# A change to a kernel

A Trainium2 kernel in raw Bass. Each change is traced through the code before it is run; then its result is given, and at the end why.

## The inputs

The reference program's inputs, by name, type and shape:

~~~text
x: float32 [64, 32, 256]
cond_2048: float32 [64, 256]
L0_cond_ada_w: float32 [256, 1536]
L0_cond_ada_b: float32 [1536]
L0_cond_qkv_w: float32 [256, 6144]
L0_cond_qkv_b: float32 [6144]
L0_cond_out_w: float32 [2048, 256]
L0_cond_out_b: float32 [256]
L0_cond_ffn_w1: float32 [256, 1024]
L0_cond_ffn_b1: float32 [1024]
L0_cond_ffn_w2: float32 [1024, 256]
L0_cond_ffn_b2: float32 [256]
L1_cond_W_ih: float32 [256, 768]
L1_cond_W_hh: float32 [256, 768]
L1_cond_b_ih: float32 [768]
L1_cond_b_hh: float32 [768]
L2_cond_rms_weight: float32 [256]
L2_cond_Wk: float32 [256, 256]
L2_cond_Wo: float32 [256, 256]
L2_cond_ln_gamma: float32 [256]
L2_cond_ln_beta: float32 [256]
L3_cond_coupling: float32 [256, 256]
L3_cond_bias: float32 [256]
~~~

## The kernel

This version passes the check below. Parts that the changes do not touch are left out, as marked.

~~~python
import numpy as np
import concourse.bass as bass
from concourse import mybir
F32 = mybir.dt.float32
F32R = mybir.dt.float32r
BF16 = mybir.dt.bfloat16
ACT = mybir.ActivationFunctionType
ALU = mybir.AluOpType
AX = mybir.AxisListType
P = 128
B, T, D = 64, 32, 256
KC = D // P
TOK = B * T
NG = 4
GT = TOK // NG
GB = B // NG
NT = GT // P
BT = P // T
HEADS, DH = 16, 128
NU = 4
HU = HEADS // NU
INNER = HEADS * DH
MLP = 4 * D
MC = MLP // P
# ... lines 25 to 31 stand in the diff
K2 = 1 - A_ * BETA
K3 = 1 - A_ * BETA * K2
K4 = 1 - 2 * A_ * BETA * K3
K5 = 1 - (A_ * BETA / 3) * (1 + 2 * K2 + 2 * K3 + K4)
W1 = (A_ * C_ / 3) * (1 - BETA * (2 * A_ - 2 * A_ ** 2 * BETA + 2 * A_ ** 3 * BETA ** 2))
W2 = (A_ * C_ / 3) * (2 - BETA * (2 * A_ - 2 * A_ ** 2 * BETA))
# ... lines 38 to 60 left out
GRU_ACT = ("r0", "z0", "zc0", "n0", "r1", "zc1", "z1", "n1")
GI_STEPS = (4, 9, 13, 18, 22, 27, 31, 36)
RK_ACT = ("V5", "th1a", "th1b", "sq1", "V4", "th2a", "th2b", "sq2", "th3a", "th3b", "sq3", "Da", "Db", "th4a", "th4b",
          "sq4", "V3")
RK_DVE = ("q", "U2", "Z2", "w1", "q2a", "q2b",
          "t3", "s1", "Z3", "w2", "q3a", "q3b",
# ... lines 67 to 80 stand in the diff
    return 1 + at(step, RK_POOL, name) - (1 if step >= 0 else 0)
def build(nc, xT, cond, ada_w, qkv_w, out_w, ffn_w1, ffn_w2, w_ih, w_hh, wk, wo, coup, vecs, out):
    from contextlib import ExitStack
    ctx = ExitStack()
    base = (nc.sbuf_base + 127) // 128 * 128
    end = nc.sbuf_usable_end
    KB = 1024
# ... lines 88 to 91 left out
    def row(at_, *tiles):
        made = []
        for name, shape, dtype in tiles:
            t, at_ = place(name, shape, dtype, at_)
            made.append(t)
        return (*made, at_)
    with ctx:
        x_all, ada, vec, cnd, ones, eps_t, gb, idle, perm = row(
# ... lines 100 to 112 left out
        sq0, xc0, sq1, xc1, x_end = row(x_off, ("sq0", [P, KC, GT], F32), ("xc0", [P, KC, GT], F32),
                                        ("sq1", [P, KC, GT], F32), ("xc1", [P, KC, GT], F32))
        x_hi, x_lo, xc, sq = (x_hi0, x_hi1), (x_lo0, x_lo1), (xc0, xc1), (sq0, sq1)
# ... lines 116 to 127 left out
        (xtb, xtb_end) = row(a_w, ("xtb", [P, KC, T + 1, B], F32))
        (xorig, fc, fsq, frs, gel, ysc, ih_raw, hh, ih_hi, ih_lo, wk_sb, wo_sb, cp, blk, blk_part, f_end) = row(
            xtb_end, ("xorig", [P, KC, TOK], F32), ("fc", [P, KC, GT], F32),
            ("fsq", [P, KC, GT], F32), ("frs", [P, GT], F32), ("gel", [P, 2, GT], F32), ("ysc", [P, KC, GT], F32),
            ("ih_raw", [P, KC, 3 * D], F32), ("hh", [P, KC, 3 * D], F32),
            ("ih_hi", [P, KC, 3 * D], F32R), ("ih_lo", [P, KC, 3 * D], F32R),
            ("wk_sb", [P, KC, D], F32), ("wo_sb", [P, KC, D], F32), ("cp", [P, KC, D], F32),
            ("blk", [P, KC, NBLK, B], F32), ("blk_part", [P, KC, B], F32))
        (y_hi, y_lo, gi, y_end) = row(
            perm, ("y_hi", [P, KC, TOK], F32R), ("y_lo", [P, KC, TOK], F32R), ("gi", [P, 6, T, B], F32))
# ... lines 138 to 145 stand in the diff
        (wqr, wo_c, wo_m, s_mx, s_rs, att, awo_sb, blk_old, s_end) = row(
            perm + 80 * KB, ("wqr", [P, KC, P], F32), ("wo_c", [P, KC, D], F32), ("wo_m", [P, KC], F32), ("s_mx", [P, 2, B], F32),
            ("s_rs", [P, NBLK * B], F32), ("att", [P, KC, B], F32), ("awo_sb", [P, KC, B], F32), ("blk_old", [P, KC, B], F32))
        keys, keys2, k_end = row(xtb_end + 24 * KB, ("keys", [P, KC, NBLK * B], F32), ("keys2", [P, KC, NBLK * B], F32))
        assert g_end <= a_w and s_end <= perm + 88 * KB and k_end <= xtb_end + 32 * KB
        RKN = ("q", "qraw", "q2", "q3", "q4", "w", "w4", "Z2", "Z3", "Z4", "E1", "U3", "U4", "V3", "V4", "m", "b4", "P", "D0", "D1", "D2", "th0", "th1")
        rk = {}
# ... lines 153 to 155 left out
        cpc, ident, db, off = row(off, ("cpc", [P, KC, D], F32), ("ident", [P, P], F32), ("db", [P, 8], F32))
        assert off <= xtb_end + 24 * KB
        ps = ctx.enter_context(nc.psum_tensor("ps", [P, 8, 512], F32))
        PJ = (0, 1)
        SB = 2
        OB = (3, 4)
        YB = (5, 6)
        TB = 7
        UP = (PJ[0], PJ[1], SB)
        ACC = (OB, YB, OB, PJ)
        def up_bank(k):
            return UP[k % 3] if k < MC * (NG - 1) else (*YB, SB)[k % 3]
        RK_PSUM = (("t3", 0, 0), ("U2", 0, 1), ("s1", 0, 2), ("s2", 0, 3),
                   ("s3", 0, 2), ("s4", 0, 3), ("qsq", 1, 0), ("V5", 6, 0))
        for n, bank, slot in RK_PSUM:
# ... lines 171 to 176 stand in the diff
        ld_x, ld_x0, ld_v, ld_ada = sem("ld_x"), sem("ld_x0"), sem("ld_v"), sem("ld_ada")
        ld_w = [sem(f"ld_w{i}") for i in range(2)]
        ld_ffn = [sem(f"ld_ffn{i}") for i in range(2)]
        ld_stage, ld_late, ld_early = sem("ld_stage"), sem("ld_late"), sem("ld_early")
        hi0, mod0, ld_ada2 = sem("hi0"), sem("mod0"), sem("ld_ada2")
        consts, ada_mm, ada_dn, w_hi0, w_rdy, pool_w, wo_rdy = (sem(n) for n in (
            "consts", "ada_mm", "ada_dn", "w_hi0", "w_rdy", "pool_w", "wo_rdy"))
        ln_pe, ln_dve, ln_act, ln_pool, x1_hi, x1_lo = (sem(n) for n in (
            "ln_pe", "ln_dve", "ln_act", "ln_pool", "x1_hi", "x1_lo"))
        proj_done, act_evac, dve_evac, scores_done, soft, exp_done = (sem(n) for n in (
            "proj_done", "act_evac", "dve_evac", "scores_done", "soft", "exp_done"))
        x_sum, sq_sum = sem("x_sum"), sem("sq_sum")
        pv_done, ohi_done, olo_done, out_done, gate_done = (sem(n) for n in (
            "pv_done", "ohi_done", "olo_done", "out_done", "gate_done"))
        l2_pe, l2_dve, l2_act, l2_pool, m_hi_s, m_lo_s, fw_1, fw_2 = (sem(n) for n in (
            "l2_pe", "l2_dve", "l2_act", "l2_pool", "m_hi_s", "m_lo_s", "fw_1", "fw_2"))
        l2_mod, acc_done, ld_xo, xo_done, new_rows, y_old_hi, y_old, gb_done = (sem(n) for n in (
            "l2_mod", "acc_done", "ld_xo", "xo_done", "new_rows", "y_old_hi", "y_old", "gb_done"))
        up_done, gel_done, glo_done, down_done, fgate, ffn_out = (sem(n) for n in (
            "up_done", "gel_done", "glo_done", "down_done", "fgate", "ffn_out"))
# ... lines 197 to 207 stand in the diff
            lo = 2 * which
            bs = bass.ds(g * GB, GB) if not isinstance(g, int) else slice(g * GB, g * GB + GB)
            if c is not None:
                return ada[:, lo + c, bs].unsqueeze(2).to_broadcast([P, GB, T])
            return ada[:, lo:lo + 2, bs].unsqueeze(3).to_broadcast([P, KC, GB, T])
# ... lines 213 to 225 left out
        def quarter(tile, j, c=None):
            rows = tile[:, :, 8 * j:8 * j + 8, :]
            return rows.rearrange("p c t b -> p c (t b)") if c is None else rows[:, c].rearrange("p t b -> p (t b)")
# ... lines 229 to 232 left out
        def start_counts(engine, name):
            for s in counts_from_one[name]:
                engine.sem_inc(s, RK_START - 2 if s is rk_dve else 1)
# ... lines 236 to 281 left out
        def _(pe):
# ... lines 283 to 485 left out
            def keep_warm(n, bank=TB):
                for _ in range(n):
                    pe.matmul(ps[:, bank, 0:P], idle[:, :], idle[:, :], start=True, stop=True)
# ... lines 489 to 537 left out
            def pool_ahead(t):
# ... lines 539 to 543 left out
                if t == 27:
                    pe.wait_ge(p_cen, 2)
# ... lines 546 to 581 left out
                recur(t)
            def keys7_mm():
                pe.wait_ge(blk7, 1)
                for c in range(KC):
                    for k in range(KC):
# ... lines 587 to 623 stand in the diff
                for c in range(KC):
                    r = pe.matmul(ps[:, VAR_BANK[j], :], ones[:, :],
                                  yt2[:, c, 8 * j:8 * j + 8, :].rearrange("p t b -> p (t b)"),
                                  start=c == 0, stop=c == KC - 1)
                r.then_inc(p_var, 1)
            def twice(ap):
                return ap.unsqueeze(1).to_broadcast([P, 2, B])
            def coupled(k, c, kk, first, last):
                th, w = rk[f"th{k % 2}"][:, kk, :], cpc[:, kk, c * P:c * P + P]
                if last:
                    return pe.matmul(ps[:, RK_BANK[k % 2][c], 0:B], w, th, start=first, stop=last)
                return pe.matmul(ps[:, RK_BANK[k % 2][c], 0:2 * B], w, twice(th), start=first, stop=last)
            def linear(k, z):
                for c in range(KC):
# ... lines 638 to 644 stand in the diff
                coupled(k, 0, 0, False, False)
                tanh_done(t, k, "b")
                coupled(k, 0, 1, False, True).then_inc(rk_pe, 1)
                coupled(k, 1, 0, False, False)
                coupled(k, 1, 1, False, True).then_inc(rk_pe, 1)
            def chunks_together(t, k):
                tanh_done(t, k, "a")
                coupled(k, 0, 0, False, False)
                coupled(k, 1, 0, False, False)
# ... lines 654 to 665 stand in the diff
                chunks_together(t, 3)
                pe.wait_ge(rk_dve, RK_START + at(t, RK_DVE, "Z4"))
                linear(4, "Z4")
                chunks_in_turn(t, 4)
        @block.scalar
        def _(act):
            def ln_square(g):
                act.wait_ge(ln_dve, 2 * g + 1)
                act.activation(sq[g % 2][:, :, :], xc[g % 2][:, :, :], ACT.Square).then_inc(ln_act, 1)
            def ln_sqrt(g):
# ... lines 676 to 680 left out
                act.activation(rs[:, :], ps[:, TB, :], ACT.Sqrt, bias=eps_t[:, 0:1]).then_inc(ln_act, 1)
            def high(g):
                act.wait_ge(ln_pool, 3 * g)
                act.activation(x_hi[g % 2][:, :, :], xc[g % 2][:, :, :], ACT.Copy).then_inc(x1_hi, 1)
            def query(n, u, h):
# ... lines 686 to 690 left out
                act.activation(qk[:, 0, h % 2, :], ps[:, PJ[0], :], ACT.Identity,
                               bias=col("qkv_b", HU * u + h)).then_inc(act_evac, 1)
            def value(n, i):
# ... lines 694 to 696 left out
                act.activation(V[:, i, :], ps[:, PJ[0], :], ACT.Copy).then_inc(act_evac, 1)
            def exp(U):
                act.wait_ge(soft, len(SOFT) * U + 2)
                act.activation(Pr[:, :, :], Pr[:, :, :], ACT.Exp, scale=DH ** -0.5).then_inc(exp_done, 1)
            def out_high(U, u, h):
                act.wait_ge(pv_done, 1 + 4 * U + h + 1)
                act.wait_ge(out_done, 1 + 4 * U + max(h - 1, 0))
                act.activation(o_hi[:, h % 2, :], ps[:, OB[h % 2], :], ACT.Identity,
                               bias=col("qkv_b", 2 * HEADS + HU * u + h)).then_inc(ohi_done, 1)
# ... lines 706 to 815 left out
            def gates_out(j, n):
                m = n if j else FIRST_GATES[n]
                act.wait_ge(gi_mm, 6 * j + n + 1)
                act.activation(gi[:, m, 8 * j:8 * j + 8, :].rearrange("p t b -> p (t b)"), ps[:, PJ[n % 2], :],
                               ACT.Identity, bias=gb[:, m:m + 1]).then_inc(gi_act, 1)
            def recur(t):
# ... lines 822 to 828 left out
                def keep_out(c):
                    act.activation(zcg[:, c, :], az[:, c, :], ACT.Sigmoid, scale=-1.0).then_inc(gru_act, 1)
                def candidate(c):
                    wait_dve(f"pre_n{c}")
                    act.activation(ng[:, c, :], pn[:, c, :], ACT.Tanh).then_inc(gru_act, 1)
# ... lines 834 to 853 left out
                if j < NG - 1:
                    for m in range((GI_STEPS[s_ - 1] if s_ else 0) // 6, GI_STEPS[s_] // 6):
                        gates_out(j + 1, m)
                if t in (29, 30):
                    c = t - 29
# ... lines 859 to 867 stand in the diff
                act.wait_ge(p_pe, at(0, POOL_PE, matmul))
# ... lines 869 to 901 stand in the diff
                for c in range(KC):
                    act.activation(rk[f"D{t % 3}"][:, c, :], xtb[:, c, min(t, T), :], ACT.Identity, scale=C_,
                                   bias=db[:, c:c + 1]).then_inc(rk_act, 1)
            def scaled(name, factor):
# ... lines 906 to 923 stand in the diff
                def tanhs(k, src, step, names):
                    for c in range(KC):
                        if step >= 0:
                            dve_done(names[c], step)
                        act.activation(rk[f"th{k % 2}"][:, c, :], rk[src][:, c, :], ACT.Tanh).then_inc(rk_act, 1)
                def square(src, factor):
# ... lines 930 to 942 stand in the diff
                tanhs(4, "q4", t, ("q4a", "q4b"))
                square("q4", C_ / 9)
                dve_done("P")
                scaled("V3", K3)
        @block.vector
        def _(dve):
# ... lines 949 to 951 left out
            dve.memset(eps_t[:, :], LN_EPS).then_inc(consts, 1)
            def ln_center(g):
# ... lines 954 to 958 left out
                dve.tensor_tensor(xc[g % 2][:, :, :], group(x_all, g),
                                  ps[:, TB, :].unsqueeze(1).to_broadcast([P, KC, GT]), ALU.subtract).then_inc(ln_dve, 1)
# ... lines 961 to 963 left out
            def low(g):
                dve.wait_ge(x1_hi, g)
                dve.tensor_tensor(x_lo[g % 2][:, :, :], xc[g % 2][:, :, :], x_hi[g % 2][:, :, :].bitcast(F32), ALU.subtract).then_inc(x1_lo, 1)
            def key(n, u, h):
# ... lines 968 to 970 left out
                dve.tensor_scalar(qk[:, 1, h % 2, :], ps[:, PJ[1], :], col("qkv_b", HEADS + HU * u + h), None,
                                  ALU.add).then_inc(dve_evac, 1)
            def value(n, i):
# ... lines 974 to 976 left out
                dve.tensor_copy(V[:, i, :], ps[:, PJ[1], :]).then_inc(dve_evac, 1)
            def out_low(U, u, h):
                dve.wait_ge(ohi_done, 4 * U + h + 1)
                dve.scalar_tensor_tensor(o_lo[:, h % 2, :], ps[:, OB[h % 2], :], col("qkv_b", 2 * HEADS + HU * u + h),
                                         o_hi[:, h % 2, :].bitcast(F32), ALU.add, ALU.subtract).then_inc(olo_done, 1)
# ... lines 982 to 1021 left out
            def l2_modulate(g, which, op, needs):
                for c in range(KC):
                    dve.wait_ge(l2_mod, at(g - 1, LN2_MOD, needs[c]))
                    rows = by_batch(fc[:, c, :])
# ... lines 1026 to 1153 left out
            for k in range(4, MC * NG):
# ... lines 1155 to 1173 left out
                if m == 7 and g == NG - 2:
                    dve.wait_ge(iw_hi, 1)
                    dve.tensor_tensor(ih_lo[:, :, :], ih_raw[:, :, :], ih_hi[:, :, :].bitcast(F32), ALU.subtract).then_inc(iw_lo, 1)
                    dve.tensor_copy(gb[:, 4:6], vec[:, VEC["b_ih"] + 4:VEC["b_ih"] + 6])
                    dve.tensor_tensor(gb[:, 0:4], vec[:, VEC["b_ih"]:VEC["b_ih"] + 4], vec[:, VEC["b_hh"]:VEC["b_hh"] + 4],
                                      ALU.add).then_inc(gb_done, 1)
            dve.wait_ge(up_done, MC * NG)
            dve.tensor_copy(ht[:, 0, :, :], cnd[:, :, :]).then_inc(h0, 1)
            def tail_gate(c, rows, n):
                dve.scalar_tensor_tensor(rows(ysc[:, c, :]), rows(ps[:, ACC[NG - 1][c], :]), col("ffn_b2", c),
                                         gate2(NG - 1, c, n), ALU.add, ALU.mult).then_inc(fgate, 1)
# ... lines 1185 to 1189 left out
            for c in range(KC):
                dve.wait_ge(fgate, KC * (NG - 1) + c + 1)
                dve.tensor_tensor(xtb[:, c, 0:8, B - GB:B].rearrange("p t b -> p b t"), first_rows(ysc[:, c, :]),
                                  first_rows(group(xorig, NG - 1, c)), ALU.add).then_inc(new_rows, 1)
# ... lines 1194 to 1199 left out
            tail_gate(1, other_rows, T - 8)
            def step(name, r):
                r.then_inc(p_dve, 1)
            def done(name):
                dve.wait_ge(p_dve, at(0, POOL_DVE, name))
# ... lines 1205 to 1211 stand in the diff
            step("wo_c", dve.tensor_tensor(wo_c[:, :, :], wo_sb[:, :, :], wo_m[:, :].unsqueeze(2).to_broadcast([P, KC, D]),
                                           ALU.subtract))
            def prepare_rk(t):
                if t == 1:
                    dve.wait_ge(ffn_out, KC * NG)
                    dve.tensor_scalar(db[:, 0:KC], vec[:, VEC["l3_bias"]:VEC["l3_bias"] + KC], C_, -C_ * SHIFT, ALU.mult,
                                      ALU.add).then_inc(db_done, 1)
# ... lines 1219 to 1221 left out
                    dve.tensor_copy(rk["qraw"][:, :, :], cnd[:, :, :])
                if t == 4:
                    dve.tensor_scalar(rk["P"][:, :, :], cnd[:, :, :], C_, -C_ * SHIFT, ALU.mult, ALU.add).then_inc(rk_dve, 1)
            def center(j, c):
                dve.wait_ge(p_mean, j + 1)
                dve.tensor_tensor(quarter(yt, j, c), quarter(xtb, j, c), ps[:, MEAN_BANK[j], :], ALU.subtract).then_inc(p_cen, 1)
            dve.wait_ge(h0, 1)
            def recur(t):
                old, new = ht[:, t % 2, :, :], ht[:, (t + 1) % 2, :, :]
                def pe_(name):
                    dve.wait_ge(gru_pe, at(t, GRU_PE, name))
                def act_(name):
                    dve.wait_ge(gru_act, at(t, GRU_ACT, name))
# ... lines 1235 to 1238 left out
                def pre_r(c):
                    pe_(f"r{c}")
                    dve.tensor_tensor(ar[:, c, :], ps[:, R_BANK[c], 0:B], gate(0, c), ALU.add).then_inc(gru_dve, 1)
                def pre_z(c):
                    pe_(f"z{c}")
                    dve.tensor_tensor(az[:, c, :], ps[:, Z_BANK[c], 0:B], gate(1, c), ALU.add).then_inc(gru_dve, 1)
                def r_hn(c):
                    pe_(f"hn{c}")
                    act_(f"r{c}")
                    dve.scalar_tensor_tensor(rn[:, c, :], ps[:, N_BANK[c], 0:B], col("b_hh", 4 + c), rg[:, c, :],
                                             ALU.add, ALU.mult).then_inc(gru_dve, 1)
                def pre_n(c):
                    mine(f"r_hn{c}")
                    dve.tensor_tensor(pn[:, c, :], rn[:, c, :], gate(2, c), ALU.add).then_inc(gru_dve, 1)
                def z_h(c):
                    act_(f"z{c}")
                    dve.tensor_tensor(zh[:, c, :], zg[:, c, :], old[:, c, :], ALU.mult).then_inc(gru_dve, 1)
                def zc_n(c):
                    act_(f"n{c}")
                    dve.tensor_tensor(zn[:, c, :], ng[:, c, :], zcg[:, c, :], ALU.mult).then_inc(gru_dve, 1)
                def state(c):
# ... lines 1260 to 1262 left out
                    dve.tensor_tensor(new[:, c, :], zn[:, c, :], zh[:, c, :], ALU.add).then_inc(gru_dve, 1)
# ... lines 1264 to 1290 left out
            dve.wait_ge(blk_done, 3 * NBLK)
            dve.wait_ge(gru_dve, len(GRU_DVE) * T)
            dve.tensor_tensor(blk[:, :, OLD, :], blk_old[:, :, :], ht[:, T % 2, :, :], ALU.add).then_inc(blk7, 1)
            spread = [P, NBLK, B]
            old, new = slice(0, OLD * B), slice(OLD * B, NBLK * B)
# ... lines 1296 to 1336 stand in the diff
                for c in range(KC):
# ... lines 1338 to 1368 stand in the diff
                def pool(name, step=t):
                    dve.wait_ge(rk_pool, rk_pool_count(step, name))
                def act_done(name):
                    dve.wait_ge(rk_act, RK_ACT_START + at(t, RK_ACT, name))
                def coupling(k, c):
                    dve.wait_ge(rk_pe, 8 * t + 2 * (k - 1) + c + 1)
                    return ps[:, RK_BANK[k % 2][c], 0:B]
                def half(name, c):
                    return rk[name][:, c, :]
                def inc(r):
                    r.then_inc(rk_dve, 1)
                if t:
                    mine("qb", t - 1)
# ... lines 1382 to 1400 stand in the diff
                act_done("sq2")
                inc(STT(r_["w"], r_["qsq"], -C_, r_["q2"], Ad, M))
                a2 = coupling(2, 0)
                mine("w2")
                inc(dve.tensor_tensor(half("q3", 0), a2, half("w", 0), Su))
# ... lines 1406 to 1421 left out
                inc(dve.tensor_scalar(r_["P"], r_["s4"], C_ * (CLAMP - SHIFT), C_ * (-CLAMP - SHIFT), ALU.min, ALU.max))
# ... lines 1423 to 1425 left out
                inc(dve.tensor_tensor(r_["E1"], r_[f"D{(t + 1) % 3}"], r_["P"], Su))
# ... lines 1427 to 1430 left out
            dve.wait_ge(rk_dve, RK_START + len(RK_DVE) * T)
            dve.tensor_scalar(r_["q"], r_["qraw"], CLAMP, -CLAMP, ALU.min, ALU.max).then_inc(rk_dve, 1)
        @block.gpsimd
        def _(pool):
            TT, TS = pool.tensor_tensor, pool.tensor_scalar
            def modulate(buf, factors, which_scale, which_shift, g, s_dve, s_pool, before=0):
                pool.wait_ge(s_dve, 2 * (g + before) + 2)
                TT(buf[:, :, :], buf[:, :, :], factors[:, :].unsqueeze(1).to_broadcast([P, KC, GT]), ALU.mult).then_inc(s_pool, 1)
# ... lines 1439 to 1498 left out
            def finish(g, t0=0):
                rows = by_batch if t0 == 0 else other_rows
# ... lines 1501 to 1505 left out
            def split_old():
                old = B - GB
# ... lines 1508 to 1538 left out
            def split_inputs(j):
# ... lines 1540 to 1544 left out
                TT(y_lo[:, :, at8], xtb[:, :, t8, :].rearrange("p c t b -> p c (t b)"), y_hi[:, :, at8].bitcast(F32),
                   ALU.subtract).then_inc(y_split, 1)
            def split_row(t):
                bs = slice(B * t, B * t + B)
                pool.tensor_copy(y_hi[:, :, bs], xtb[:, :, t, :]).then_inc(y_part, 1)
                pool.wait_ge(y_part, 1 + t - 2 * 8 + 1)
                TT(y_lo[:, :, bs], xtb[:, :, t, :], y_hi[:, :, bs].bitcast(F32), ALU.subtract).then_inc(y_split, 1)
            def keep_state(t):
                row_ = xtb[:, :, t, :]
                if t == T - 1:
                    pool.wait_ge(blk_done, 3 * NBLK - 1)
                    TT(blk_old[:, :, :], blk_part[:, :, :], row_, ALU.add).then_inc(blk_done, 1)
                    pool.wait_ge(blk_done, 3 * NBLK)
                pool.wait_ge(gru_dve, at(t, GRU_DVE, "h1"))
                TT(row_, row_, ht[:, (t + 1) % 2, :, :], ALU.add).then_inc(gru_out, 1)
                n, i = t // BLK, t % BLK
                if i and t < T - 1:
                    pool.wait_ge(gru_out, t + 1)
                    if i > 1:
                        pool.wait_ge(blk_done, (BLK - 1) * n + i - 1)
                    so_far = xtb[:, :, t - 1, :] if i == 1 else blk_part[:, :, :]
                    to = blk_part[:, :, :] if i < BLK - 1 else blk[:, :, n, :]
                    TT(to, so_far, row_, ALU.add).then_inc(blk_done, 1)
# ... lines 1568 to 1574 left out
            r_ = {n: rk[n][:, :, :] for n in rk}
            pool.memset(r_["m"], 1.0).then_inc(id_ones, 1)
            pool.wait_ge(id_ones, 1)
            pool.affine_select(ident[:, :], rk["m"][:, :, :].rearrange("p c b -> p (c b)"), [[-1, P]], ALU.is_equal, 0.0, base=0,
                               channel_multiplier=1).then_inc(id_done, 1)
            def add_beta(j):
                pool.wait_ge(p_cen, 2 * j + 2)
                for c in range(KC):
# ... lines 1583 to 1606 stand in the diff
                if t in (8, 16, 24):
                    pool.wait_ge(p_fin, t // 8)
                pool.wait_ge(rk_dve, RK_START + at(t + 1, RK_DVE, "q"))
                TT(xtb[:, :, t, :], xtb[:, :, t, :], r_["q"], ALU.add).then_inc(rk_pool, 1)
            for t in range(T):
                drow, dnext = r_[f"D{t % 3}"], r_[f"D{(t + 1) % 3}"]
                def dve_(name):
                    pool.wait_ge(rk_dve, RK_START + at(t, RK_DVE, name))
                def act_(name):
# ... lines 1616 to 1632 stand in the diff
            keep(T - 1)
def _features(a):
    a = np.asarray(a)
    return np.moveaxis(a.reshape(-1, P, *a.shape[1:]), 0, 1)
def kernel(**inputs):
    import concourse.bacc as bacc
# ... lines 1639 to 1666 left out
~~~

## The check

Each version is built for the chip and then run in the instruction-level simulator with its race detector on. The run must end, and the outputs must be finite and agree with the reference within bounds. A version can fail by a data race, a semaphore race, a deadlock, NaN or inf, wrong values, a read of memory that it has not written, or a refusal by the build. The simulator fills memory that was never written with NaN and refuses most reads of bytes that still belong to an earlier tile.

## Change 1, to the kernel above

~~~diff
--- before.py
+++ after.py
@@ -25,7 +25,7 @@
 NBLK, BLK = 8, T // 8
 DT, EPSILON, ALPHA, BETA, CLAMP = 0.01, 0.08, 0.7, 0.8, 20.0
 LN_EPS = 1e-6
-WARM_GRU, WARM_START = 10, 40
+WARM_GRU, WARM_START = 10, 12
 C_ = DT / 2
 A_ = EPSILON * C_
 SHIFT = ALPHA / BETA
@@ -67,14 +67,15 @@
           "s2", "Z4", "s3", "w3", "q4a", "q4b",
           "s4", "P", "w4", "E1", "qa", "qb")
 RK_POOL = ("store", "U4", "m", "b4", "U3")
-POOL_DVE = ("score_vec", "wo_sum", "wqr", "wo_mean", "wo_c", "scaled06", "resid06", "score06", "max06", "scaled7", "resid7", "score7", "score_max", "score_sub",
-            "att_mul0", "att0", "att1", "recip", "awo")
-POOL_PE = ("score06", "rms06", "rms7", "score7", "sum", "awo")
-POOL_ACT = ("copy0", "square0", "copy1", "square1", "ln06", "inv06", "sq06", "square7", "copy7", "ln7", "inv7", "sq7", "exp")
-LOG_EXP = "natural_log_exp_and_others"
+POOL_DVE = ("score_vec", "wo_sum", "wqr", "wo_mean", "wo_c", "copy7", "scaled06", "max06", "scaled7", "score_max", "score_sub",
+            "mul0", "att0", "mul1", "att1", "recip", "awo")
+POOL_PE = ("score06", "rms06", "score7", "rms7", "blocks0", "blocks1", "sum")
+POOL_ACT = ("copy0", "square0", "copy1", "square1", "ln06", "inv06", "square7", "ln7", "inv7", "exp")
+RK_FIRST = ("V3", "V4", "sq1", "V5")
+LOG_EXP, EXP_TANH = "natural_log_exp_and_others", "exp_and_others"
 OLD = NBLK - 1
 RK_START = 3
-RK_ACT_START = 5
+RK_ACT_START = 4 - 5
 def at(step, events, name):
     return step * len(events) + events.index(name) + 1
 def rk_pool_count(step, name):
@@ -138,8 +139,8 @@
         (ht, ar, az, rg, zg, zcg, ng, zh, rn, pn, zn, g_end) = row(
             perm + 88 * KB, ("ht", [P, 2, KC, B], F32), *[(n, [P, KC, B], F32) for n in (
                 "ar", "az", "rg", "zg", "zcg", "ng", "zh", "rn", "pn", "zn")])
-        (frs4, s_r2, s_sc, s_at, s_wb, s_wb1, l_end) = row(
-            perm + 32 * KB, ("frs4", [P, T, B], F32), ("s_r2", [P, NBLK * B], F32), ("s_sc", [P, NBLK, B], F32), ("s_at", [P, NBLK, B], F32),
+        (frs4, s_sc, s_at, s_wb, s_wb1, l_end) = row(
+            perm + 32 * KB, ("frs4", [P, T, B], F32), ("s_sc", [P, NBLK, B], F32), ("s_at", [P, NBLK, B], F32),
             ("s_wb", [P, NBLK, B], F32), ("s_wb1", [P, NBLK, B], F32))
         assert l_end <= perm + 80 * KB and y_end == perm + 80 * KB
         yt, yt2, _ = row(perm, ("yt", [P, KC, T, B], F32), ("yt2", [P, KC, T, B], F32))
@@ -171,6 +172,7 @@
             rk[n] = ps[:, bank, KC * B * slot:KC * B * (slot + 1)].rearrange("p (c b) -> p c b", b=B)
         RK_BANK = ((SB, OB[0]), (OB[1], YB[0]))
         R_BANK, Z_BANK, N_BANK = (SB, OB[0]), (OB[1], YB[0]), (YB[1], TB)
+        BLK_OUT = (TB, SB)
         MEAN_BANK, VAR_BANK = (*PJ, *YB), (*OB, *PJ)
         def sem(name):
             return ctx.enter_context(nc.semaphore(name))
@@ -197,11 +199,12 @@
         iw_hi, iw_lo, y0_hi, y0_lo, y_part, y_split, gi_mm, gi_act = (sem(n) for n in (
             "iw_hi", "iw_lo", "y0_hi", "y0_lo", "y_part", "y_split", "gi_mm", "gi_act"))
         h0, gru_pe, gru_act, gru_dve, gru_out = (sem(n) for n in ("h0", "gru_pe", "gru_act", "gru_dve", "gru_out"))
-        p_pe, p_dve, p_act, p_keys, p_mean, p_cen, p_y, p_sq, p_var, p_dev, p_norm, p_beta, p_fin, blk_done, blk7, p_y1, p_awo, p_mul1 = (
+        p_pe, p_dve, p_act, p_keys, p_mean, p_cen, p_y, p_sq, p_var, p_dev, p_norm, p_beta, p_fin, blk_done, blk7, p_y1, p_awo, p_late = (
             sem(n) for n in ("p_pe", "p_dve", "p_act", "p_keys", "p_mean", "p_cen", "p_y", "p_sq", "p_var", "p_dev",
-                             "p_norm", "p_beta", "p_fin", "blk_done", "blk7", "p_y1", "p_awo", "p_mul1"))
+                             "p_norm", "p_beta", "p_fin", "blk_done", "blk7", "p_y1", "p_awo", "p_late"))
         rk_pe, rk_act, rk_dve, rk_pool, rk0, db_done, id_ones, id_done, stored = (sem(n) for n in (
             "rk_pe", "rk_act", "rk_dve", "rk_pool", "rk0", "db_done", "id_ones", "id_done", "stored"))
+        rk_th0, rk_first = sem("rk_th0"), sem("rk_first")
         def col(name, i):
             return vec[:, VEC[name] + i:VEC[name] + i + 1]
         def ada_rows(which, g, c=None):
@@ -587,37 +590,35 @@
                         r = pe.matmul(ps[:, SB, c * B:c * B + B], wk_sb[:, k, c * P:c * P + P], blk[:, k, OLD, :],
                                       start=k == 0, stop=k == KC - 1)
                 r.then_inc(p_keys, 1)
+            def score7():
+                pe.wait_ge(p_dve, at(0, POOL_DVE, "copy7"))
+                for k in range(KC):
+                    r = pe.matmul(ps[:, OB[1], 0:B], wqr[:, k, :], keys[:, k, OLD * B:], start=k == 0, stop=k == KC - 1)
+                r.then_inc(p_pe, 1)
             def rms7():
                 pe.wait_ge(p_act, at(0, POOL_ACT, "square7"))
                 for k in range(KC):
                     r = pe.matmul(ps[:, OB[0], 0:B], ones[:, :], keys2[:, k, OLD * B:], start=k == 0, stop=k == KC - 1)
                 r.then_inc(p_pe, 1)
-            def score7():
-                pe.wait_ge(p_act, at(0, POOL_ACT, "copy7"))
+            def blocks_out(c):
                 for k in range(KC):
-                    r = pe.matmul(ps[:, OB[1], 0:B], wqr[:, k, :], keys[:, k, OLD * B:], start=k == 0, stop=k == KC - 1)
+                    r = pe.matmul(ps[:, BLK_OUT[c], :], wo_c[:, k, c * P:c * P + P],
+                                  blk[:, k, :, :].rearrange("p n b -> p (n b)"), start=k == 0, stop=k == KC - 1)
                 r.then_inc(p_pe, 1)
             def weight_sum():
                 pe.wait_ge(id_done, 1)
                 pe.wait_ge(p_act, at(0, POOL_ACT, "exp"))
-                pe.wait_ge(p_dve, at(0, POOL_DVE, "score7"))
+                pe.wait_ge(p_dve, at(0, POOL_DVE, "scaled7"))
                 for n in range(NBLK):
                     r = pe.matmul(ps[:, OB[1], 0:B], ident[:, :], s_at[:, n, :], start=n == 0, stop=n == NBLK - 1)
                 r.then_inc(p_pe, 1)
-            def att_out():
-                pe.wait_ge(p_dve, at(0, POOL_DVE, "att1"))
-                for c in range(KC):
-                    for k in range(KC):
-                        r = pe.matmul(ps[:, TB, c * B:c * B + B], wo_c[:, k, c * P:c * P + P], att[:, k, :],
-                                      start=k == 0, stop=k == KC - 1)
-                r.then_inc(p_pe, 1)
             keys7_mm()
+            score7()
             rms7()
-            score7()
+            blocks_out(0)
+            blocks_out(1)
+            weight_sum()
             mean_mm(2)
-            keep_warm(20)
-            weight_sum()
-            att_out()
             mean_mm(3)
             for j in range(4):
                 pe.wait_ge(p_sq, j + 1)
@@ -638,7 +639,6 @@
                     pe.matmul(ps[:, RK_BANK[k % 2][c], 0:2 * B], ident[:, :], twice(rk[z][:, c, :]), start=True, stop=False)
             def tanh_done(t, k, half):
                 pe.wait_ge(rk_act, RK_ACT_START + at(t, RK_ACT, f"th{k}{half}"))
-            keep_warm(WARM_START)
             pe.wait_ge(id_done, 1)
             def chunks_in_turn(t, k):
                 tanh_done(t, k, "a")
@@ -654,12 +654,27 @@
                 tanh_done(t, k, "b")
                 coupled(k, 0, 1, False, True).then_inc(rk_pe, 1)
                 coupled(k, 1, 1, False, True).then_inc(rk_pe, 1)
+            def first_evaluation():
+                pe.wait_ge(rk_th0, KC)
+                pe.wait_ge(p_dev, 3)
+                pe.wait_ge(p_cen, 6)
+                for c in range(KC):
+                    coupled(1, c, 0, True, False)
+                    coupled(1, c, 1, False, False)
+                pe.wait_ge(rk_dve, RK_START)
+                for c in range(KC):
+                    pe.matmul(ps[:, RK_BANK[1][c], 0:B], ident[:, :], rk["E1"][:, c, :], start=False, stop=True).then_inc(rk_pe, 1)
             for t in range(T):
-                pe.wait_ge(rk_dve, RK_START + at(t - 1, RK_DVE, "E1") if t else RK_START)
-                linear(1, "E1")
-                chunks_together(t, 1)
+                if t:
+                    pe.wait_ge(rk_dve, RK_START + at(t - 1, RK_DVE, "E1"))
+                    linear(1, "E1")
+                    chunks_together(t, 1)
+                else:
+                    first_evaluation()
                 pe.wait_ge(rk_dve, RK_START + at(t, RK_DVE, "Z2"))
                 linear(2, "Z2")
+                if t == 0:
+                    keep_warm(WARM_START)
                 chunks_in_turn(t, 2)
                 pe.wait_ge(rk_dve, RK_START + at(t, RK_DVE, "Z3"))
                 linear(3, "Z3")
@@ -859,9 +874,21 @@
                     act.wait_ge(p_keys, c + 1)
                     act.activation(keys[:, c, 0:OLD * B], ps[:, PJ[c], 0:OLD * B], ACT.Copy).then_inc(p_act, 1)
                     act.activation(keys2[:, c, 0:OLD * B], ps[:, PJ[c], 0:OLD * B], ACT.Square).then_inc(p_act, 1)
+            def first_tanh():
+                act.wait_ge(rk_dve, RK_START - 1)
+                for c in range(KC):
+                    act.activation(rk["th1"][:, c, :], rk["qraw"][:, c, :], ACT.Tanh).then_inc(rk_th0, 1)
+            def first_scaled():
+                for name, factor in (("V3", K3), ("V4", K4)):
+                    act.activation(rk[name][:, :, :], rk["P"][:, :, :], ACT.Copy, scale=factor).then_inc(rk_first, 1)
+                act.activation(rk["w4"][:, :, :], rk["qraw"][:, :, :], ACT.Square, scale=(C_ / 3) ** 0.5).then_inc(rk_first, 1)
             act.wait_ge(gb_done, 1)
             for t in range(T):
                 recur(t)
+                if t == 25:
+                    first_tanh()
+                if t == 26:
+                    first_scaled()
             def act_event(name):
                 return at(0, POOL_ACT, name)
             def inverse_rms(cols, bank, matmul, ln):
@@ -869,33 +896,25 @@
                 act.activation(s_rs[:, cols], ps[:, bank, 0:cols.stop - cols.start], ACT.Ln, bias=eps_t[:, 0:1]).then_inc(p_act, 1)
                 act.wait_ge(p_act, act_event(ln))
                 act.activation(s_rs[:, cols], s_rs[:, cols], ACT.Exp, scale=-0.5).then_inc(p_act, 1)
-                act.wait_ge(p_act, act_event(ln) + 1)
-                act.activation(s_r2[:, cols], s_rs[:, cols], ACT.Square).then_inc(p_act, 1)
             act.preload_act_table_set(LOG_EXP)
             inverse_rms(slice(0, OLD * B), PJ[1], "rms06", "ln06")
-            act.wait_ge(p_keys, KC + 1)
-            last = ps[:, SB, 0:KC * B].rearrange("p (c b) -> p c b", b=B)
-            act.activation(keys2[:, :, OLD * B:], last, ACT.Square).then_inc(p_act, 1)
-            act.activation(keys[:, :, OLD * B:], last, ACT.Copy).then_inc(p_act, 1)
+            act.wait_ge(p_dve, at(0, POOL_DVE, "copy7"))
+            act.activation(keys2[:, :, OLD * B:], keys[:, :, OLD * B:], ACT.Square).then_inc(p_act, 1)
             inverse_rms(slice(OLD * B, NBLK * B), OB[0], "rms7", "ln7")
             act.wait_ge(p_dve, at(0, POOL_DVE, "score_sub"))
             act.activation(s_at[:, :, :], s_at[:, :, :], ACT.Exp).then_inc(p_act, 1)
             def squares(j):
-                act.wait_ge(*((p_y1, 1) if j == 1 else (p_y, max(j, 1))))
+                act.wait_ge(*((p_y1, j) if j in (1, 2) else (p_y, 1 + j // 3)))
                 act.activation(quarter(yt2, j), quarter(yt, j), ACT.Square).then_inc(p_sq, 1)
+            def log_var(j, n=1):
+                f4 = frs4[:, 8 * j:8 * (j + n), :].rearrange("p t b -> p (t b)")
+                act.wait_ge(p_var, j + n)
+                act.activation(f4, ps[:, VAR_BANK[j]:VAR_BANK[j] + n, :].rearrange("p j n -> p (j n)"), ACT.Ln,
+                               bias=eps_t[:, 0:1]).then_inc(p_dev, 1)
             def inverse_dev(j):
                 f4 = frs4[:, 8 * j:8 * j + 8, :].rearrange("p t b -> p (t b)")
-                act.wait_ge(p_var, j + 1)
-                act.activation(f4, ps[:, VAR_BANK[j], :], ACT.Ln, bias=eps_t[:, 0:1]).then_inc(p_dev, 1)
-                act.wait_ge(p_dev, 2 * j + 1)
+                act.wait_ge(p_dev, (1, 3, 4, 4)[j])
                 act.activation(f4 if j else ps[:, VAR_BANK[j], :], f4, ACT.Exp, scale=-0.5).then_inc(p_dev, 1)
-            def inverse_dev_both():
-                f4 = frs4[:, 16:T, :].rearrange("p t b -> p (t b)")
-                act.wait_ge(p_var, 4)
-                act.activation(f4, ps[:, VAR_BANK[2]:VAR_BANK[3] + 1, :].rearrange("p j n -> p (j n)"), ACT.Ln,
-                               bias=eps_t[:, 0:1]).then_inc(p_dev, 1)
-                act.wait_ge(p_dev, 5)
-                act.activation(f4, f4, ACT.Exp, scale=-0.5).then_inc(p_dev, 1)
             def drive(t):
                 if t in (8, 16, 24):
                     act.wait_ge(p_fin, t // 8)
@@ -906,18 +925,19 @@
                 act.activation(rk[name][:, :, :], rk["P"][:, :, :], ACT.Copy, scale=factor).then_inc(rk_act, 1)
             squares(0)
             squares(1)
+            log_var(0)
+            inverse_dev(0)
             squares(2)
-            inverse_dev(0)
             squares(3)
-            inverse_dev(1)
+            log_var(1)
+            act.wait_ge(p_cen, 8)
+            act.activation(rk["V5"][:, :, :], rk["P"][:, :, :], ACT.Copy, scale=K5).then_inc(rk_first, 1)
             act.wait_ge(db_done, 1)
             act.wait_ge(rk0, 1)
             drive(0)
-            inverse_dev_both()
-            act.preload_act_table(ACT.Tanh)
+            log_var(2, 2)
+            act.preload_act_table_set(EXP_TANH)
             drive(1)
-            act.wait_ge(rk_dve, RK_START - 1)
-            scaled("V3", K3)
             for t in range(T):
                 def dve_done(name, step=t):
                     act.wait_ge(rk_dve, RK_START + at(step, RK_DVE, name))
@@ -930,13 +950,15 @@
                     act.activation(rk["qsq"][:, :, :], rk[src][:, :, :], ACT.Square, scale=factor ** 0.5).then_inc(rk_act, 1)
                 if t:
                     dve_done("P", t - 1)
-                scaled("V5", K5)
-                tanhs(1, "qraw", t - 1, ("qa", "qb"))
-                dve_done("q")
-                square("q", C_ / 3)
-                scaled("V4", K4)
+                    scaled("V5", K5)
+                    tanhs(1, "qraw", t - 1, ("qa", "qb"))
+                    dve_done("q")
+                    square("q", C_ / 3)
+                    scaled("V4", K4)
                 tanhs(2, "q2", t, ("q2a", "q2b"))
                 square("q2", C_ / 3)
+                if 1 <= t + 1 <= 3:
+                    inverse_dev(t + 1)
                 tanhs(3, "q3", t, ("q3a", "q3b"))
                 square("q3", 2 * C_ / 3)
                 drive(t + 2)
@@ -1205,7 +1227,7 @@
             step("score_vec", dve.tensor_tensor(s_mx[:, 0, 0:KC], vec[:, VEC["rms_w"]:VEC["rms_w"] + KC], cnd[:, :, 1], ALU.mult))
             step("wo_sum", dve.reduce_sum(wo_m[:, :], wo_sb[:, :, :], axis=AX.X))
             done("score_vec")
-            step("wqr", dve.tensor_scalar(wqr[:, :, :], s_mx[:, 0, 0:KC].unsqueeze(2).to_broadcast([P, KC, P]), -0.5, None, ALU.mult))
+            step("wqr", dve.tensor_scalar(wqr[:, :, :], s_mx[:, 0, 0:KC].unsqueeze(2).to_broadcast([P, KC, P]), 1.0, None, ALU.mult))
             done("wo_sum")
             step("wo_mean", dve.tensor_scalar(wo_m[:, :], wo_m[:, :], 1.0 / D, None, ALU.mult))
             done("wo_mean")
@@ -1296,41 +1318,35 @@
             scores_ = s_sc[:, :, :].rearrange("p n b -> p (n b)")
             def act_done_(name):
                 dve.wait_ge(p_act, at(0, POOL_ACT, name))
-            resid = s_wb[:, :, :].rearrange("p n b -> p (n b)")
-            def scored(part, cols, score_ps, rms_ps):
+            def scored(part, cols, score_ps):
                 act_done_(f"inv{part}")
                 dve.wait_ge(p_pe, at(0, POOL_PE, f"score{part}"))
                 step(f"scaled{part}", dve.tensor_tensor(scores_[:, cols], score_ps, s_rs[:, cols], ALU.mult))
-                act_done_(f"sq{part}")
-                step(f"resid{part}", dve.scalar_tensor_tensor(resid[:, cols], rms_ps, LN_EPS, s_r2[:, cols], ALU.add, ALU.mult))
-                done(f"resid{part}")
-                step(f"score{part}", dve.scalar_tensor_tensor(scores_[:, cols], resid[:, cols], 3.0, scores_[:, cols],
-                                                              ALU.subtract, ALU.mult))
-            scored("06", old, ps[:, PJ[0], 0:OLD * B], ps[:, PJ[1], 0:OLD * B])
-            done("score06")
+            dve.wait_ge(p_keys, KC + 1)
+            step("copy7", dve.tensor_copy(keys[:, :, OLD * B:], ps[:, SB, 0:KC * B].rearrange("p (c b) -> p c b", b=B)))
+            scored("06", old, ps[:, PJ[0], 0:OLD * B])
+            done("scaled06")
             step("max06", dve.reduce_max(s_mx[:, 1, :], s_sc[:, 0:OLD, :].rearrange("p n b -> p b n"), axis=AX.X))
-            scored("7", new, ps[:, OB[1], 0:B], ps[:, OB[0], 0:B])
-            done("score7")
+            scored("7", new, ps[:, OB[1], 0:B])
+            done("scaled7")
             step("score_max", dve.tensor_tensor(s_mx[:, 1, :], s_mx[:, 1, :], s_sc[:, OLD, :], ALU.max))
             done("score_max")
             step("score_sub", dve.tensor_tensor(s_at[:, :, :], s_sc[:, :, :], s_mx[:, 1, :].unsqueeze(1).to_broadcast(spread),
                                                 ALU.subtract))
-            center(2, 0)
             act_done_("exp")
-            step("att_mul0", dve.tensor_tensor(s_wb[:, :, :], blk[:, 0, :, :], s_at[:, :, :], ALU.mult))
-            done("att_mul0")
-            step("att0", dve.reduce_sum(att[:, 0, :], s_wb[:, :, :].rearrange("p n b -> p b n"), axis=AX.X))
-            dve.wait_ge(p_mul1, 1)
-            step("att1", dve.reduce_sum(att[:, 1, :], s_wb1[:, :, :].rearrange("p n b -> p b n"), axis=AX.X))
+            for c, weighted in enumerate((s_wb, s_wb1)):
+                dve.wait_ge(p_pe, at(0, POOL_PE, f"blocks{c}"))
+                step(f"mul{c}", dve.tensor_tensor(weighted[:, :, :], ps[:, BLK_OUT[c], :].rearrange("p (n b) -> p n b", b=B),
+                                                  s_at[:, :, :], ALU.mult))
+                done(f"mul{c}")
+                step(f"att{c}", dve.reduce_sum(att[:, c, :], weighted[:, :, :].rearrange("p n b -> p b n"), axis=AX.X))
             dve.wait_ge(p_pe, at(0, POOL_PE, "sum"))
             step("recip", dve.reciprocal(s_mx[:, 0, :], ps[:, OB[1], 0:B]))
             done("recip")
-            dve.wait_ge(p_pe, at(0, POOL_PE, "awo"))
             awo = ps[:, SB, 0:KC * B].rearrange("p (c b) -> p c b", b=B)
-            step("awo", dve.tensor_tensor(awo, ps[:, TB, 0:KC * B].rearrange("p (c b) -> p c b", b=B),
-                                          s_mx[:, 0, :].unsqueeze(1).to_broadcast([P, KC, B]), ALU.mult))
-            dve.tensor_tensor(awo_sb[:, :, :], ps[:, TB, 0:KC * B].rearrange("p (c b) -> p c b", b=B),
-                              s_mx[:, 0, :].unsqueeze(1).to_broadcast([P, KC, B]), ALU.mult).then_inc(p_awo, 1)
+            sum_inverse = s_mx[:, 0, :].unsqueeze(1).to_broadcast([P, KC, B])
+            step("awo", dve.tensor_tensor(awo, att[:, :, :], sum_inverse, ALU.mult))
+            dve.tensor_tensor(awo_sb[:, :, :], att[:, :, :], sum_inverse, ALU.mult).then_inc(p_awo, 1)
             done("awo")
             def add_att(j):
                 dve.wait_ge(p_cen, 2 * j + 2)
@@ -1338,31 +1354,26 @@
                     rows = yt[:, c, 8 * j:8 * j + 8, :]
                     r = dve.tensor_tensor(rows, rows, awo[:, c, :].unsqueeze(1).to_broadcast([P, 8, B]), ALU.add)
                 r.then_inc(p_y, 1)
-            def normalise(j):
-                dve.wait_ge(p_dev, 2 * min(j, 2) + 2)
-                factor = frs4[:, 8 * j:8 * j + 8, :].rearrange("p t b -> p (t b)") if j else ps[:, VAR_BANK[j], :]
-                for c in range(KC):
-                    r = dve.scalar_tensor_tensor(quarter(yt, j, c), quarter(yt, j, c), col("ln_gamma", c), factor,
-                                                 ALU.mult, ALU.mult)
-                r.then_inc(p_norm, 1)
             add_att(0)
+            center(2, 0)
             center(2, 1)
-            add_att(2)
             center(3, 0)
             center(3, 1)
             add_att(3)
-            normalise(0)
+            dve.wait_ge(p_dev, 2)
+            for c in range(KC):
+                r = dve.scalar_tensor_tensor(quarter(yt, 0, c), quarter(yt, 0, c), col("ln_gamma", c), ps[:, VAR_BANK[0], :],
+                                             ALU.mult, ALU.mult)
+            r.then_inc(p_norm, 1)
             dve.wait_ge(p_norm, 1)
             dve.wait_ge(p_beta, 1)
             dve.tensor_tensor(quarter(xtb, 0), quarter(xtb, 0), quarter(yt, 0), ALU.add).then_inc(rk0, 1)
             r_ = {n: rk[n][:, :, :] for n in rk}
             STT = dve.scalar_tensor_tensor
             M, Ad, Su = ALU.mult, ALU.add, ALU.subtract
-            normalise(1)
             dve.wait_ge(rk_dve, RK_START - 1)
             dve.wait_ge(rk_act, 2)
             dve.tensor_tensor(r_["E1"], r_["D0"], r_["P"], Su).then_inc(rk_dve, 1)
-            normalise(2)
             for t in range(T):
                 def mine(name, step=t):
                     dve.wait_ge(rk_dve, RK_START + at(step, RK_DVE, name))
@@ -1382,19 +1393,24 @@
                     inc(dve.tensor_scalar(r_["q"], r_["qraw"], CLAMP, -CLAMP, ALU.min, ALU.max))
                 else:
                     inc(dve.tensor_copy(r_["q"], r_["qraw"]))
+                if t == 0:
+                    dve.wait_ge(p_dev, 4)
                 inc(STT(r_["U2"], r_["P"], -K2, r_[f"D{t % 3}"], M, Ad))
                 mine("U2")
                 inc(STT(r_["Z2"], r_["q"], 1 - A_ * C_, r_["U2"], M, Ad))
-                if t == 0:
-                    normalise(3)
-                act_done("sq1")
-                inc(STT(r_["w"], r_["qsq"], -(C_ + 1), r_["q"], Ad, M))
+                if t:
+                    act_done("sq1")
+                else:
+                    dve.wait_ge(rk_first, 1 + RK_FIRST.index("sq1"))
+                inc(STT(r_["w"], r_["qsq" if t else "w4"], -(C_ + 1), r_["q"], Ad, M))
                 a1 = coupling(1, 0)
                 mine("w1")
                 inc(dve.tensor_tensor(half("q2", 0), a1, half("w", 0), Su))
                 inc(dve.tensor_tensor(half("q2", 1), coupling(1, 1), half("w", 1), Su))
                 pool("U3", t - 1)
                 inc(STT(r_["t3"], r_["q"], 0.5, r_["U3"], M, Ad))
+                if t == 0:
+                    dve.wait_ge(rk_first, 1 + RK_FIRST.index("V5"))
                 inc(STT(r_["s1"], r_["q"], W1, r_["V5"], M, Ad))
                 mine("t3")
                 inc(STT(r_["Z3"], r_["q2"], -A_ * C_, r_["t3"], M, Ad))
@@ -1583,24 +1599,30 @@
                     r = TS(quarter(xtb, j, c), quarter(xtb, j, c), col("ln_beta", c), None, ALU.add)
                 r.then_inc(p_beta, 1)
             add_beta(0)
-            add_beta(1)
-            pool.wait_ge(p_act, at(0, POOL_ACT, "exp"))
-            TT(s_wb1[:, :, :], blk[:, 1, :, :], s_at[:, :, :], ALU.mult).then_inc(p_mul1, 1)
             pool.wait_ge(p_awo, 1)
-            pool.wait_ge(p_cen, 4)
-            for c in range(KC):
-                rows = yt[:, c, 8:16, :]
-                r = TT(rows, rows, awo_sb[:, c, :].unsqueeze(1).to_broadcast([P, 8, B]), ALU.add)
-            r.then_inc(p_y1, 1)
-            for j in range(2, 4):
-                add_beta(j)
-            def add_in(j, c):
-                pool.wait_ge(p_norm, j + 1)
-                pool.wait_ge(p_beta, j + 1)
-                return TT(quarter(xtb, j, c), quarter(xtb, j, c), quarter(yt, j, c), ALU.add)
-            add_in(1, 0)
-            add_in(1, 1).then_inc(p_fin, 1)
-            pool.wait_ge(rk_act, RK_ACT_START)
+            for j in (1, 2):
+                pool.wait_ge(p_cen, 2 * j + 2)
+                for c in range(KC):
+                    rows = yt[:, c, 8 * j:8 * j + 8, :]
+                    r = TT(rows, rows, awo_sb[:, c, :].unsqueeze(1).to_broadcast([P, 8, B]), ALU.add)
+                r.then_inc(p_y1, 1)
+            def late_rows(n):
+                j, i = 1 + n // 6, n % 6
+                c, y, x = i % KC, quarter(yt, j, i % KC), quarter(xtb, j, i % KC)
+                if i < 2:
+                    pool.wait_ge(p_dev, 4 + j)
+                    TT(y, y, frs4[:, 8 * j:8 * j + 8, :].rearrange("p t b -> p (t b)"), ALU.mult).then_inc(p_late, 1)
+                    return
+                pool.wait_ge(p_late, n - 1)
+                if i < 4:
+                    TS(y, y, col("ln_gamma", c), col("ln_beta", c), ALU.mult, ALU.add).then_inc(p_late, 1)
+                    return
+                r = TT(x, x, y, ALU.add).then_inc(p_late, 1)
+                if i == 5:
+                    pool.wait_ge(p_late, n + 1)
+                    pool.sem_inc(p_fin, 1)
+            pool.wait_ge(rk_first, 1 + RK_FIRST.index("V3"))
+            pool.wait_ge(rk_act, 2)
             TT(r_["U3"], r_["D0"], r_["V3"], ALU.subtract).then_inc(rk_pool, 1)
             pool.wait_ge(rk0, 1)
             def keep(t):
@@ -1616,17 +1638,18 @@
                     pool.wait_ge(rk_act, RK_ACT_START + at(t, RK_ACT, name))
                 if t:
                     keep(t - 1)
-                act_("V4")
+                if t:
+                    act_("V4")
+                else:
+                    pool.wait_ge(rk_first, 1 + RK_FIRST.index("V4"))
                 TT(r_["U4"], drow, r_["V4"], ALU.subtract).then_inc(rk_pool, 1)
                 dve_("q2b")
                 TT(r_["m"], r_["q2"], r_["q"], ALU.subtract).then_inc(rk_pool, 1)
                 pool.wait_ge(rk_pool, rk_pool_count(t, "m"))
                 TT(r_["b4"], r_["U4"], r_["m"], ALU.add).then_inc(rk_pool, 1)
-                if t < 4:
+                if t < 18:
                     dve_("Z4")
-                    r = add_in(2 + t // 2, t % 2)
-                    if t % 2:
-                        r.then_inc(p_fin, 1)
+                    late_rows(t)
                 if t + 1 < T:
                     act_("V3")
                     TT(r_["U3"], dnext, r_["V3"], ALU.subtract).then_inc(rk_pool, 1)
~~~

### Trace

1. The diff, in order.
- Constants: `WARM_START` 12; new `POOL_DVE`, `POOL_PE`, `POOL_ACT`, `RK_FIRST`; `RK_ACT_START = 4 - 5`.
- Layout: `s_r2` dropped, so `s_sc` and its followers move down. `BLK_OUT = (TB, SB)`, banks 7 and 2.
- Semaphores: `p_mul1` becomes `p_late`; `rk_th0` and `rk_first` are new.
- PE: `score7` before `rms7`; `blocks_out` replaces `att_out`; `first_evaluation`; `keep_warm` moved.
- ACT: `first_tanh` and `first_scaled` at t = 25 and 26; `log_var` split from `inverse_dev`; step 0 skips five events.
- DVE: `copy7`, no Newton correction, `mul0/1` from PSUM, only quarter 0 normalised, new waits at t = 0.
- Pool: attention added for quarters 1 and 2; `late_rows` over t < 18.

2. Pool-phase counts. DVE issues copy7 (6), scaled06 (7), max06, scaled7, score_max, score_sub, mul0, att0, mul1, att1, recip, awo, exactly the tuple order. PE issues score7 (3), rms7 (4), blocks0 (5), blocks1 (6), sum (7). ACT issues ln06 (5), inv06, square7 (7), ln7, inv7, exp (10). Names of the earlier parts, such as wqr or copy1, keep their positions. The counts agree.

3. Can this phase wait in a circle? copy7 needs `p_keys` KC+1 from `keys7_mm`, first on PE. score7 needs copy7; square7 needs copy7; rms7 needs square7; inv7 needs rms7; scaled7 needs inv7 and score7; exp needs score_sub; `weight_sum` needs exp and scaled7. DVE's muls need only exp and blocks0/1, and PE issues those before `weight_sum`. There is no cycle.

4. Banks of the attention. `blocks_out(1)` overwrites bank 2, where the new keys stood; their reader copy7 is complete because score7 waited for it. Bank 7 last held GRU sums, and `blk7` follows the wait on all `gru_dve`. `weight_sum` reuses bank 4 after scaled7. The awo write into bank 2 follows mul1, with `done("mul1")` and `done("recip")` between. Each DVE op has at most one PSUM input, as the Trainium skill's PSUM page requires. `blk` is complete: DVE waited for `blk_done` and wrote OLD before `blk7`. `wo_c` is event 5, below copy7's 6.

5. Is the value still right? The old score was -0.5·s·r·((m+eps)·r² - 3), a Newton refinement of s·r; the new factor 1.0 gives s·r. Projecting each block before the weighted sum equals projecting the sum. The precision left is that of Ln and Exp; the ScalarE page puts exp at up to 165 ULP, about 2e-5, small for a softmax score.

6. Layer-norm chain. `squares` waits p_y 1, p_y1 1, p_y1 2, p_y 2; DVE supplies `add_att(0)` and `add_att(3)`, Pool quarters 1 and 2 after p_cen 4 and 6. PE reaches mean_mm(2) and (3) after `weight_sum`, so centers 2 and 3 run. p_dev counts: log_var(0) 1, inverse_dev(0) 2, log_var(1) 3, log_var(2,2) 4, then 5, 6, 7. `(1, 3, 4, 4)[j]` waits for the matching logarithm in every case. DVE's wait for 2 covers the factor in bank 3.

7. Does ACT block itself on `rk0` before log_var(2,2)? `rk0` needs p_dev 2, p_norm 1 and p_beta 1, all available earlier. `VAR_BANK[2]:VAR_BANK[3]+1` is banks 0 and 1, and p_var 4 needs p_sq 4, already given by squares(3).

8. PSUM reuse at step 0. U2 is the first DVE write of bank 0; `dve.wait_ge(p_dev, 4)` stands just before it. V5 lies in bank 6, also `MEAN_BANK[3]`; ACT waits `p_cen` 8 first. qsq in bank 1 is first written by ACT after q2, downstream of p_dev 4. keep_warm writes bank 7 while the open groups are in banks 2 and 3, so no bits are cleared there.

9. `first_evaluation`. Banks are `RK_BANK[1]` = 4 and 5. Bank 4's last reader is log_var(1), p_dev 3; bank 5's is center(2, ·), p_cen 6. Both are waited for. th1 comes from rk_th0 2. The first matmul starts each bank over 2B columns, the second adds, and ident times E1 closes columns 0:B after `RK_START`. Two increments keep rk_pe at 1 and 2 for `coupling(1, c)`. The writer of `cpc` is left out; the chain through rk_dve 2 and DVE's late p_cen increments covers a DVE writer in `prepare_rk`.

10. Early tiles. rk_dve 2 means P is written (start count 1, P one more), and P follows the qraw copy and the `ffn_out` wait that frees the old area. So th1, V3, V4 and w4 at t = 25 and 26 read written bytes. rk_first reaches 1 V3, 2 V4, 3 sq1, 4 V5. DVE waits 3 before reading w4 and 4 before s1; Pool waits 1 for U3 and 2 for U4. P, qraw and w4 are overwritten only after those waits.

11. rk_act. drive(0) and drive(1) give 4. Step 0 issues 12 of 17 events. th2a is at position 6, so the wait is -1+6 = 5, which is 4+1. V3 of step 0: -1+17 = 16 = 4+12. th1a of step 1: -1+17+2 = 18, after V5 17. Step 31 ends at -1+544 = 543 = 16+31·17. Pool's first U3 waits 2, enough for D0.

12. `late_rows`. n = 0: j = 1, wait p_dev 5, which is inverse_dev(1), issued by ACT in step 0 after sq2. n = 2 waits p_late 1, so op 0 is complete; after the first two ops of each quarter, op n depends on n-2, and n-1 counts exactly that. n = 5 waits p_late 6 and then raises p_fin to 1. n = 12 waits p_dev 7; n = 17 raises p_fin to 3.

13. Could p_fin come too late? drive(8) is issued in ACT step 6; p_fin 1 comes in Pool step 5 after Z4(5), needing nothing of step 6. drive(16) is in step 14 against Pool 11, drive(24) in 22 against 17. keep(8) stands in Pool's step 9. No cycle arises. Beta is added once, in the `TS` with gamma, since add_beta remains only for quarter 0. All Pool operands are SBUF, and each core reads its own partitions.

14. Tables. `exp_and_others` holds exp and tanh per the ScalarE page, so the Exp of inverse_dev inside the loop is served.

15. Weighing: no step leaves a fault. The riskiest new access is the step-0 write of U2 into bank 0, which log_var(2,2) reads; `dve.wait_ge(p_dev, 4)` closes it. The remaining doubt is unprinted lines and the dropped refinement. The forecast is that the version passes.

Verdict before the run: it passes the check (chance of passing: 82 in 100).

### Result

The version passed the check.

## Why change 1 passed

A near version failed with a data race:

~~~text
PsumBankConflict: PSUM bank conflict (core 0): Activation READ(ps) and the earlier DVE READ(ps) both use PSUM bank 2, partitions 0-31, and nothing orders them: the earlier instruction is DVE instruction #900 and engine Activation is only synchronized with DVE instructions through #899.
Prior Instruction I-10301 : DVE TensorCopy wait:S[p_keys]>=3 out=[dt.float32@keys_138_set+448:[[1024, 128], [512, 2], [1, 64]]] in=[dt.float32@ps_set+1024:[[4096, 128], [1, 128]]]  update:S[p_dve]++1
[cut]
~~~

From that version to this one:

~~~diff
--- before.py
+++ after.py
@@ -899,7 +899,6 @@
             act.preload_act_table_set(LOG_EXP)
             inverse_rms(slice(0, OLD * B), PJ[1], "rms06", "ln06")
-            act.wait_ge(p_keys, KC + 1)
-            last = ps[:, SB, 0:KC * B].rearrange("p (c b) -> p c b", b=B)
-            act.activation(keys2[:, :, OLD * B:], last, ACT.Square).then_inc(p_act, 1)
+            act.wait_ge(p_dve, at(0, POOL_DVE, "copy7"))
+            act.activation(keys2[:, :, OLD * B:], keys[:, :, OLD * B:], ACT.Square).then_inc(p_act, 1)
             inverse_rms(slice(OLD * B, NBLK * B), OB[0], "rms7", "ln7")
             act.wait_ge(p_dve, at(0, POOL_DVE, "score_sub"))
~~~

The easiest place to break is bank 2 (`SB`) just after `keys7_mm`. DVE copies the new keys out of it: `step("copy7", dve.tensor_copy(keys[:, :, OLD * B:], ps[:, SB, 0:KC * B]...))`. ACT needs the same values squared. In the passing version ACT waits with `act.wait_ge(p_dve, at(0, POOL_DVE, "copy7"))`, count 6, and squares `keys` in SBUF. Copy7 is thus the only reader of the keys in bank 2, and the wait also orders ACT behind the write of `keys`.

The near version had ACT wait `p_keys` for KC + 1 = 3 and square `last`, a view of bank 2. The message shows DVE TensorCopy `wait:S[p_keys]>=3` reading `ps_set+1024`. One increment releases both engines, and ACT is synchronized only through DVE #899 while the copy is #900. The message names only an Activation READ; it is likely that Square, the one ACT read of bank 2 among the lines that differ.

The rule is in the message and the Trainium skill's PSUM page: two engines must not access one bank and quadrant together, reads against reads included. That page measured errors and wrong data on trn2; this pair on a chip is not run.

PE reuses bank 2 in `blocks_out(1)` only after `score7` waited for copy7.

The trace in hindsight. The forecast was right. Steps 3 and 4 carry the place that matters: "square7 needs copy7", and copy7 as the reader that `score7` waited for. The trace never asked whether ACT and DVE could read bank 2 together, and step 15 named bank 0 under U2 as the riskiest access instead; that one is real and closed by `dve.wait_ge(p_dev, 4)`.

The recount gives copy7 6, exp 10, th2a 5, and 543 for the last `rk_act` count. Step 9 left the writer of `cpc` unseen, and step 2 relied on unprinted earlier event positions; the pass settles both in the simulator only. It also settles the dropped refinement of step 5 within the check's bounds.

To carry over. When a change hands one PSUM result to two engines, check that the second either waits for the first engine's read or takes an SBUF copy; waiting on the producing matmul alone leaves two reads of one bank unordered.
